# A change to a kernel

A Trainium2 kernel in raw Bass. Each change is traced through the code before it is run; then its result is given, and at the end why.

## The inputs

From the reference program:

~~~python
kernel_name = 'mk_gnn_preln_d4_gnn_r32_31e075'
~~~

The reference program's inputs, by name, type and shape:

~~~text
x: float32 [3125, 128]
src: int32 [50000]
dst: int32 [50000]
L0_gnn_W_lin: float32 [128, 128]
L0_gnn_W_agg: float32 [128, 128]
L1_gnn_W_l1: float32 [256, 128]
L1_gnn_b_l1: float32 [256]
L1_gnn_W_r1: float32 [256, 128]
L1_gnn_W_l2: float32 [256, 256]
L1_gnn_b_l2: float32 [256]
L1_gnn_W_r2: float32 [256, 256]
L1_gnn_res1_W: float32 [256, 128]
L1_gnn_res1_b: float32 [256]
L1_gnn_res2_W: float32 [256, 128]
L1_gnn_res2_b: float32 [256]
L1_gnn_fc1_W: float32 [256, 256]
L1_gnn_fc1_b: float32 [256]
L1_gnn_fc2_W: float32 [256, 256]
L1_gnn_fc2_b: float32 [256]
L1_gnn_fc3_W: float32 [128, 256]
L1_gnn_fc3_b: float32 [128]
L2_gnn_W_self: float32 [128, 128]
L2_gnn_b_self: float32 [128]
L2_gnn_W_nei: float32 [128, 128]
L2_gnn_b_nei: float32 [128]
L3_gnn_W: float32 [128, 128]
L3_gnn_W_self: float32 [128, 128]
L3_gnn_a_in: float32 [4, 64]
L3_gnn_a_out: float32 [4, 64]
L3_gnn_bias: float32 [128]
L3_gnn_ln_gamma: float32 [128]
L3_gnn_ln_beta: float32 [128]
~~~

## The kernel

This version passes the check below. Parts that the changes do not touch are left out, as marked.

~~~python
from contextlib import ExitStack
import numpy as np
import concourse.bass as bass
from concourse import mybir
F32 = mybir.dt.float32
F16 = mybir.dt.float16
BF16 = mybir.dt.bfloat16
I32 = mybir.dt.int32
ALU = mybir.AluOpType
ACT = mybir.ActivationFunctionType
AX_X = mybir.AxisListType.X
P = 128
N_NODES, N_EDGES, D = 3125, 50000, 128
TILES = -(-N_NODES // P)
NP_ = TILES * P
TAIL = N_NODES - (TILES - 1) * P
EP = 125
EC = N_EDGES // EP
GROUP = 8
CHUNKS = -(-(N_EDGES // P + TILES) // (2 * GROUP)) * 2 * GROUP
STEPS = CHUNKS // (2 * GROUP)
SLOTS = 2 * GROUP
BLK = 400
NBLK = NP_ // BLK
HEADS, HD = 4, 32
H1 = 256
SC = 4 * HEADS
SPLIT = 3
NEG_BIG = -float(2.0 ** 100)
BANK = 512
DEG_COL = NP_
C_ID, C_TRI, C_TRII, C_IOTA, C_ONE, C_MASK = 0, 128, 256, 384, 384 + CHUNKS, 384 + CHUNKS + 128
# ... lines 33 to 37 left out
W_AT = {}
# ... lines 39 to 54 left out
def gnn_kernel(nc, edges, x_in, consts, weights, bias_cols, bias_rows, attn, out, dbg=None):
    with ExitStack() as ctx:
        def sb(name, shape, dt=F32):
            return ctx.enter_context(nc.sbuf_tensor(name, shape, dt))
        def sem(name):
            return ctx.enter_context(nc.semaphore(name))
        def dram(name, shape):
            return nc.dram_tensor(name, shape, F32, kind="Internal").ap()
        PS = ctx.enter_context(nc.psum_tensor("PS", [P, 8 * BANK], F32))
        cst = sb("cst", [P, C_ALL])
        ident, tri, tri_incl = cst[:, C_ID:C_ID + P], cst[:, C_TRI:C_TRI + P], cst[:, C_TRII:C_TRII + P]
        iota = cst[:, C_IOTA:C_IOTA + CHUNKS]
        ones = cst[:, C_ONE:C_ONE + P]
        neg_mask = cst[:, C_MASK:C_MASK + 1]
        W = sb("W", [P, W_ALL])
        bcol = sb("bcol", [P, B_ALL])
        brow = sb("brow", [P, ROWS, D])
        x = sb("x", [P, TILES, D])
        h = sb("h", [P, TILES, D])
        hT = sb("hT", [P, NP_])
        big = sb("big", [P, 16000])
        rdeg = sb("rdeg", [P, NP_])
        idx = sb("idx", [P, 2, CHUNKS], I32)
# ... lines 78 to 84 stand in the diff
        h1T = big[:, 0:6400].rearrange("p (c n) -> p c n", c=2)
        agg2T = big[:, 6400:12800].rearrange("p (c n) -> p c n", c=2)
        h1N = agg2T[:, 0, :].rearrange("p (t f) -> p t f", t=TILES)
        bcol_m1 = sb("bcol_m1", [P, B_ALL])
        chunk_tile = sb("chunk_tile", [P, 2, CHUNKS])
        attn_sb = sb("attn_sb", [P, SC])
        Wx = sb("Wx", [P, SC])
        score = sb("score", [P, TILES, SC])
        parts = sb("parts", [P, 2, TILES, SPLIT * HEADS])
        rT = sb("rT", [TILES, 2, HEADS, P])
        pick = sb("pick", [P, HEADS, P], BF16)
        big_id = sb("big_id", [P, P], BF16)
# ... lines 97 to 102 stand in the diff
        er = big[:, 9984:13312].rearrange("p (q k) -> p q k", q=2 * HEADS)
        ex = big[:, 13312:14976].rearrange("p (h k) -> p h k", h=HEADS)
        sender = hT[:, 0:1664].rearrange("p (h k) -> p h k", h=HEADS)
        reset = hT[:, 1664:1664 + 2 * CHUNKS].rearrange("p (a k) -> p a k", a=2)
        OHb = OH[:, :, :].bitcast(BF16)[:, :, 0:P]
        idxbuf = sb("idxbuf", [P, 2, GROUP], I32)
        zeros = sb("zeros", [P, BANK], BF16)
        st = sb("st", [P, 8, TILES])
        eps = sb("eps", [P, 2])
        masks = big[0:EP, 0:TILES * EC // 2].bitcast(BF16)
        scan = big[0:EP, TILES * EC // 2:TILES * EC // 2 * 3]
        scan_cmp = big[0:TILES, 15000:15000 + 2 * CHUNKS].rearrange("p (a b) -> p a b", a=2)
# ... lines 115 to 121 stand in the diff
        cnt_i = sb("cnt_i", [P, 2, TILES], I32)
        col = sb("col", [TILES, 4])
        col_i = sb("col_i", [TILES, 2], I32)
# ... lines 125 to 135 stand in the diff
        loaded_w = sem("loaded_w")
        loaded_b = sem("loaded_b")
        dve_step = sem("dve_step")
# ... lines 139 to 154 left out
        landed = [sem(f"landed{i}") for i in range(SLOTS)]
        oh_ready = sem("oh_ready")
        used = [sem(f"used{i}") for i in range(2)]
        round_done = sem("round_done")
# ... lines 159 to 195 left out
        mr_ready = sem("mr_ready")
        oh_again = sem("oh_again")
        ohT_summed = sem("ohT_summed")
        ohT_ready = sem("ohT_ready")
        er_summed = sem("er_summed")
        er_ready = sem("er_ready")
        arg_ready = sem("arg_ready")
        ex_ready = sem("ex_ready")
        scaled_ready = sem("scaled_ready")
# ... lines 205 to 207 left out
        dve_link = linker(nc.vector, dve_step)
        act_link = linker(nc.scalar, act_step)
        block = ctx.enter_context(nc.Block())
        def sort_dve(v, d):
            k_i, o_i = e_i[:, 1 - d, :], e_i[:, d, :]
            a, b, lo, hi, tl = (ev_f[:, i, :] for i in range(5))
# ... lines 214 to 233 left out
            v.tensor_tensor(n, end, before, ALU.subtract).then_inc(counts_ready, 1)
# ... lines 235 to 256 left out
            dve_link(v.tensor_copy(col[:, 1:2], PS[0:TILES, 2 * BANK:2 * BANK + 1]))
            dve_link(v.tensor_tensor(col[:, 2:3], col[:, 1:2], col[:, 0:1], ALU.subtract))
            past, since = scan_cmp[:, 0, :], scan_cmp[:, 1, :]
            v.tensor_scalar(past, iota[0:TILES, :], col[:, 1:2], None, ALU.is_ge).then_inc(bounds_ready, 1)
            v.wait_ge(bounds_ready, d + 1)
            dve_link(v.tensor_scalar(since, iota[0:TILES, :], col[:, 2:3], None, ALU.is_ge))
            dve_link(v.scalar_tensor_tensor(tile_sel[:, d, :], past, neg_mask[0:TILES, :], since, ALU.mult, ALU.add))
            v.wait_ge(tiles_summed, d + 1)
            v.tensor_copy(chunk_tile[:, d, :], PS[:, 3 * BANK:3 * BANK + CHUNKS])
            dve_link(v.tensor_copy(tile_off[0:1, d, :], PS[0:1, 3 * BANK:3 * BANK + CHUNKS]))
            def where_group(i, g, wait):
                if wait is not None:
# ... lines 269 to 277 stand in the diff
                where_group(0, g, 2 * NG * d if d else None)
            with v.Fori(1, NG) as i:
                for g in range(2):
# ... lines 281 to 283 left out
            dve_link(v.tensor_copy(lo_f, PS[:, 4 * BANK:4 * BANK + CHUNKS]))
            dve_link(v.scalar_tensor_tensor(p_i[:, 0, :], PS[:, 5 * BANK:5 * BANK + CHUNKS], 1024.0, lo_f,
                                            ALU.mult, ALU.add))
            dve_link(v.tensor_scalar(idx[:, d, :], p_i[:, 0, :], 8, None, ALU.arith_shift_right))
            dve_link(v.tensor_scalar(p_i[:, 1, :], p_i[:, 0, :], 255, None, ALU.bitwise_and))
            v.tensor_scalar(key[:, d, :], p_i[:, 1, :], -1.0, None, ALU.add).then_inc(sorted_ready, 1)
            v.wait_ge(sorted_ready, d + 1)
        def sort_pe(t, d):
# ... lines 292 to 295 left out
            t.matmul(PS[0:TILES, BANK:BANK + 1], n, ones[0:EP, 0:1], start=True, stop=True).then_inc(counts_summed, 1)
            t.wait_ge(chunks_ready, d + 1)
            t.matmul(PS[0:TILES, 2 * BANK:2 * BANK + 1], tri_incl[0:TILES, 0:TILES], col[:, 0:1],
                     start=True, stop=True).then_inc(chunks_summed, 1)
            t.wait_ge(bounds_ready, d + 1)
            t.matmul(PS[:, 3 * BANK:3 * BANK + CHUNKS], ones[0:TILES - 1, :], scan_cmp[0:TILES - 1, 0, :],
                     start=True, stop=True).then_inc(tiles_summed, 1)
            for k in (4, 5):
                t.matmul(PS[:, k * BANK:k * BANK + CHUNKS], zeros[:, 0:P], zeros[:, 0:CHUNKS], start=True, stop=False,
                         skip_group_check=True)
            NG = EC // (2 * U)
            def perm_group(i, g):
# ... lines 308 to 314 stand in the diff
            with t.Fori(0, NG) as i:
                for g in range(2):
                    perm_group(i, g)
            t.wait_ge(perm_used, 2 * NG * (d + 1))
            t.nop().then_inc(perm_done, 1)
        def base(r):
            return r * STEPS
        def round_act(a, r, d):
            def step(i, half, first):
                if r or not first:
                    a.wait_ge(used[half], base(r) + i)
                c = bass.ds(i * SLOTS + half * GROUP, GROUP)
                a.copy(idxbuf[:, half, :], idx[:, d, c]).then_inc(idx_ready, 1)
            for half in range(2):
                step(0, half, True)
            with a.Fori(1, STEPS) as i:
                for half in range(2):
                    step(i, half, False)
        def round_pool(p, r, table, width=D):
            def step(i):
                for half in range(2):
                    p.wait_ge(idx_ready, 2 * (base(r) + i) + half + 1)
                    p.sem_inc(gathers_begun)
                    for j in range(GROUP):
                        s = half * GROUP + j
                        p.indirect_dma_start(out=G[:, s, 0:width], out_offset=None, in_=table[:, :],
                                             in_offset=bass.IndirectOffsetOnAxis(ap=idxbuf[:, half, j:j + 1], axis=0)) \
                            .then_inc(landed[s], 16)
            with p.Fori(0, STEPS) as i:
                step(i)
        def round_dve(v, r, d, op=ALU.is_equal):
            def step(i, half, first):
                if r or not first:
                    v.wait_ge(used[half], base(r) + i)
                c = bass.ds(i * SLOTS + half * GROUP, GROUP)
                v.tensor_tensor(OH[:, half * GROUP:(half + 1) * GROUP, :],
                                iota[:, 0:P].unsqueeze(1).to_broadcast([P, GROUP, P]),
                                key[:, d, c].unsqueeze(2).to_broadcast([P, GROUP, P]), op).then_inc(oh_ready, 1)
            for half in range(2):
                step(0, half, True)
# ... lines 355 to 363 stand in the diff
            for k in range(7):
                t.matmul(PS[:, k * BANK:(k + 1) * BANK], zeros[:, 0:P], zeros[:, 0:BANK], start=True, stop=False,
                         skip_group_check=True)
        def add_to(t, where, lhsT, rhs):
            return t.matmul(where, lhsT, rhs, start=False, stop=True, skip_group_check=True)
        def round_pe(t, r, d, degrees):
# ... lines 370 to 381 stand in the diff
            for half in range(2):
                t.wait_ge(used[half], base(r + 1))
            t.drain().then_inc(round_done, 1)
        def bc(a, n):
            return a.unsqueeze(2).to_broadcast([P, a.shape[1], n])
        def norm_dve(v, n, relu):
            src = x if relu else h
            dve_link(v.tensor_reduce(st[:, 0, :], src[:, :, :], AX_X, ALU.add))
            dve_link(v.tensor_scalar(st[:, 0, :], st[:, 0, :], 1.0 / D, None, ALU.mult))
            dve_link(v.tensor_tensor(h[:, :, :], src[:, :, :], bc(st[:, 0, :], D), ALU.subtract))
            dve_link(v.tensor_tensor(scr, h[:, :, :], h[:, :, :], ALU.mult))
# ... lines 393 to 400 left out
        def norm_act(a, n):
            a.wait_ge(var_ready, n + 1)
            a.activation(st[:, 2, :], st[:, 1, :], ACT.Sqrt, bias=eps[:, 0:1], scale=1.0 / D).then_inc(std_ready, 1)
        def transposes_pe(t, src_of, sem_):
            for k in range(TILES):
                last = t.transpose(PS[:, k * P:(k + 1) * P], src_of(k), ident)
            last.then_inc(sem_, 1)
        def node_major(t, pairs, sem_):
            for k in range(TILES):
                for n, (act_T, w) in enumerate(pairs):
                    last = t.matmul(PS[:, k * P:(k + 1) * P], act_T[:, k * P:(k + 1) * P], w,
                                    start=(n == 0), stop=(n == len(pairs) - 1))
            last.then_inc(sem_, 1)
        def wt(name, c=0, width=P):
            at = W_AT[name] + c
            return W[:, at:at + width]
        def agg_dve(v, r, dst, degrees, exact_one):
            v.wait_ge(round_done, r + 1)
            if degrees:
# ... lines 420 to 427 left out
                v.tensor_tensor(h[:, :, :], ident.unsqueeze(1).to_broadcast([P, TILES, P]), bc(st[:, 5, :], P),
                                ALU.mult).then_inc(diag_ready, 1)
                v.wait_ge(rdeg_summed, n + 1)
                dve_link(v.tensor_copy(rdeg[:, :], PS[:, 0:NP_]))
                v.tensor_tensor(dst, dst, rdeg[:, :], ALU.mult).then_inc(agg_ready, 1)
            else:
                v.tensor_tensor(dst, PS[:, 0:NP_], rdeg[:, :], ALU.mult).then_inc(agg_ready, 1)
        def rdeg_pe(t, n):
            t.wait_ge(diag_ready, n)
            hf = h[:, :, :].rearrange("p t f -> p (t f)")
            for a0 in range(0, NP_, BANK):
                a1 = min(a0 + BANK, NP_)
                last = t.matmul(PS[:, a0:a1], ones, hf[:, a0:a1], start=True, stop=True)
            last.then_inc(rdeg_summed, 1)
        def ps2(bank):
            return PS[:, bank * BANK:(bank + 2) * BANK].rearrange("p (c n) -> p c n", c=2)[:, :, 0:BLK]
        def lin_pe(t, bank, terms, sem_=None):
            for ob in range(2):
                o = PS[:, (bank + ob) * BANK:(bank + ob) * BANK + BLK]
                for n, (name, c, rhs) in enumerate(terms):
                    last = t.matmul(o, wt(name, c * H1 + ob * P), rhs, start=(n == 0), stop=(n == len(terms) - 1))
            if sem_ is not None:
                last.then_inc(sem_, 1)
        def elu_act(a, n, X, bname):
            a.wait_ge(lin_ready, n)
            for ob in range(2):
                last = a.activation(blk[:, X, 0, ob, :], PS[:, (2 * X + ob) * BANK:(2 * X + ob) * BANK + BLK], ACT.Exp,
                                    bias=bcol[:, BCOL[bname] + ob:BCOL[bname] + ob + 1])
            last.then_inc(exp_ready, 1)
        def elu_dve(v, n, X, bname, dest, res=None):
            v.wait_ge(exp_ready, n)
            e, o = blk[:, X, 0, :, :], blk[:, X, 1, :, :]
            for ob in range(2):
                last = v.tensor_scalar(o[:, ob, :], PS[:, (2 * X + ob) * BANK:(2 * X + ob) * BANK + BLK],
                                bcol_m1[:, BCOL[bname] + ob:BCOL[bname] + ob + 1], -1.0, ALU.add, ALU.max)
            last.then_inc(clipped, 1)
# ... lines 464 to 469 left out
            for ob in range(2):
                at = (4 + 2 * X + ob) * BANK
                c = BCOL[res[0]] + ob
                last = v.scalar_tensor_tensor(dest[:, ob, :], PS[:, at:at + BLK], bcol[:, c:c + 1], e[:, ob, :],
                                              ALU.add, ALU.add)
            last.then_inc(act_done, 1)
# ... lines 476 to 507 left out
        def sage1_dve(v):
            with v.Fori(0, PAIRS) as i:
                for X in range(2):
                    elu_dve(v, 2 * i + 1 + X, X, "b_l1", h1T[:, :, cols(i, X)])
        def chain_dve(v):
            with v.Fori(0, PAIRS) as i:
                for X in range(2):
                    elu_dve(v, 8 + 6 * i + X + 1, X, "b_l2", blk[:, X, 1, :, :], ("res1", 4 * i + X + 1))
                for X in range(2):
                    elu_dve(v, 8 + 6 * i + 2 + X + 1, X, "fc1", blk[:, X, 1, :, :])
# ... lines 518 to 538 stand in the diff
                step(i, True)
            step(STEPS - 1, False)
        def top_pe(t, r, d):
            with t.Fori(0, STEPS) as i:
                for half in range(2):
                    n = 2 * (STEPS * d + i) + half
                    for j in range(GROUP):
# ... lines 546 to 552 stand in the diff
                    for j in range(GROUP):
                        s = half * GROUP + j
                        bank = (j % 4) * BANK
                        t.wait_ge(reduced, n * GROUP + j + 1)
                        t.matmul(PS[:, bank:bank + BANK], OHb[:, s, :],
                                 big_id[:, :].unsqueeze(1).to_broadcast([P, HEADS, P]), start=True, stop=False,
                                 skip_group_check=True)
                        for hd in range(HEADS):
                            last = t.matmul(PS[:, bank + hd * P:bank + (hd + 1) * P], pick[:, hd, :], sT[:, s, :],
                                            start=False, stop=True, skip_group_check=True)
                        last.then_inc(masked_ready, 1)
                    t.nop().then_inc(used[half], 1)
            for half in range(2):
                t.wait_ge(used[half], base(r + 1))
            t.drain().then_inc(round_done, 1)
        def top_dve(v, r, d):
            with v.Fori(0, STEPS) as i:
                for half in range(2):
                    n = 2 * (STEPS * d + i) + half
                    v.wait_ge(used[half], base(r) + i)
                    c = bass.ds(i * SLOTS + half * GROUP, GROUP)
                    v.tensor_tensor(OHb[:, half * GROUP:(half + 1) * GROUP, :],
                                    iota[:, 0:P].unsqueeze(1).to_broadcast([P, GROUP, P]),
                                    key[:, d, c].unsqueeze(2).to_broadcast([P, GROUP, P]), ALU.not_equal) \
                        .then_inc(oh_ready, 1)
                    for j in range(GROUP):
                        v.wait_ge(masked_ready, n * GROUP + j + 1)
                        bank = (j % 4) * BANK
                        v.tensor_reduce(cmax[:, :, bass.ds(i * SLOTS + half * GROUP + j, 1)].rearrange("p h k -> p (h k)"),
                                        PS[:, bank:bank + BANK].rearrange("p (h e) -> p h e", h=HEADS), AX_X, ALU.max) \
                            .then_inc(reduced, 1)
        def flat(a):
            return a.rearrange("p h k -> p (h k)")
        def guard_dve(v, d):
# ... lines 587 to 592 left out
            for hd in range(HEADS):
                v.tensor_tensor_scan(mr[:, hd, :], reset[:, 0, :], cmax[:, hd, :], NEG_BIG, ALU.add, ALU.max)
                last = v.tensor_tensor_scan(mr[:, HEADS + hd, ::-1], reset[:, 1, ::-1], cmax[:, hd, ::-1], NEG_BIG,
                                            ALU.add, ALU.max)
            dve_link(last)
            dve_link(v.tensor_tensor(cmax, mr[:, 0:HEADS, :], mr[:, HEADS:, :], ALU.max))
            v.wait_ge(recv_summed, d + 1)
            recv = PS[:, 0:4 * BANK].rearrange("p (h k) -> p h k", h=HEADS)[:, :, 0:CHUNKS]
            v.tensor_copy(mr[:, HEADS:, :], recv)
            dve_link(v.tensor_tensor(mr[:, 0:HEADS, :], recv, cmax, ALU.add))
            v.scalar_tensor_tensor(mr[:, 0:HEADS, :], mr[:, 0:HEADS, :], 0.2, mr[:, 0:HEADS, :], ALU.mult, ALU.max) \
                .then_inc(mr_ready, 1)
            v.tensor_tensor(sender, sE[:, :, 0:HEADS].rearrange("p k h -> p h k"),
# ... lines 606 to 625 stand in the diff
            v.tensor_scalar(ex, ex, 0.0, None, ALU.min).then_inc(arg_ready, 1)
        def guard_pe(t, d):
            t.wait_ge(reduced, 4 + CHUNKS * (d + 1))
            for hd in range(HEADS):
# ... lines 630 to 694 stand in the diff
            dve_link(v.reciprocal(rden[:, 1, :], den))
            hv = h[:, :, :].rearrange("p t (h f) -> p (t h) f", h=HEADS)
            dve_link(v.tensor_tensor(hv, PS[:, 0:NP_].rearrange("p (n f) -> p n f", f=HD),
                                     rden[:, 1, :].unsqueeze(2).to_broadcast([P, n, HD]), ALU.mult))
# ... lines 699 to 705 stand in the diff
        def table_rows(name):
            return T[name].rearrange("(t p) f -> p t f", p=P)
        @block.sync
        def _(sp):
            sp.dma_start(e_i[:, :, :], edges.rearrange("k (p j) -> p k j", p=EP)).then_inc(loaded_edges, 16)
            sp.dma_start(cst[:, :], consts).then_inc(loaded_consts, 16)
            sp.wait_ge(x_cleared, 1)
            with sp.Fori(0, TILES - 1) as i:
                sp.dma_start(x[:, bass.ds(i, 1), :].rearrange("p t f -> p (t f)"), x_in[bass.ds(i * P, P), :]) \
                    .then_inc(loaded_x, 16)
            sp.dma_start(x[0:TAIL, TILES - 1, :], x_in[(TILES - 1) * P:N_NODES, :]).then_inc(loaded_x, 16)
            sp.dma_start(W[:, :], weights).then_inc(loaded_w, 16)
            sp.dma_start(bcol[:, :], bias_cols).then_inc(loaded_b, 16)
            sp.dma_start(brow[:, :, :], bias_rows.unsqueeze(0).to_broadcast([P, ROWS, D])).then_inc(loaded_b, 16)
            sp.dma_start(attn_sb[:, :], attn).then_inc(loaded_b, 16)
            sp.wait_ge(h_ready, 1)
            sp.dma_start(table_rows("h0"), h[:, :, :]).then_inc(table["h0"], 16)
            sp.wait_ge(h_ready, 2)
            sp.dma_start(table_rows("h1"), h[:, :, :]).then_inc(table["h1"], 16)
            sp.wait_ge(h1_ready, 1)
            sp.dma_start(table_rows("g0"), h[:, :, :]).then_inc(table["g0"], 16)
            sp.wait_ge(h1_ready, 2)
            sp.dma_start(table_rows("g1"), h1N).then_inc(table["g1"], 16)
# ... lines 729 to 738 stand in the diff
            sp.dma_start(out[(TILES - 1) * P:N_NODES, :], x[0:TAIL, TILES - 1, :]).then_inc(stored, 16)
            sp.wait_ge(stored, 32)
        @block.gpsimd
        def _(p):
            p.memset(x[:, TILES - 1, :], 0.0).then_inc(x_cleared, 1)
            p.memset(zeros[:, :], 0.0)
            p.memset(sT[:, :, :], 0.0)
            p.memset(eps[:, :], 1e-5).then_inc(zeros_ready, 1)
# ... lines 747 to 762 stand in the diff
            v.wait_ge(zeros_ready, 1)
            norm_dve(v, 0, True)
            v.wait_ge(hT_ready, 1)
# ... lines 766 to 770 left out
            def row(a):
                return a.unsqueeze(1).to_broadcast([P, TILES, D])
            ps3 = PS[:, 0:NP_].rearrange("p (t f) -> p t f", t=TILES)
# ... lines 774 to 777 left out
            v.nop().then_inc(sumsq_ready, 1)
# ... lines 779 to 787 left out
            v.sem_inc(act_done, 2)
            sage1_dve(v)
            v.wait_ge(h1_ready, 2)
            for k in range(2):
                round_dve(v, 2 + k, 0)
                v.wait_ge(table["g1"], 16)
# ... lines 794 to 812 left out
            for d in range(2):
# ... lines 814 to 816 left out
                for k in range(SPLIT):
                    part = parts[:, d, :, k * HEADS:(k + 1) * HEADS]
                    dve_link(v.tensor_copy(ph, rest))
                    dve_link(v.tensor_copy(part, ph))
                    if k < SPLIT - 1:
                        dve_link(v.tensor_tensor(left, rest, part, ALU.subtract))
                        rest = left
            v.nop().then_inc(parts_ready, 1)
# ... lines 825 to 827 left out
            dve_link(v.tensor_tensor(comb, ps3, row(brow[:, ROW["L3_bias"], :]), ALU.add))
            v.nop().then_inc(self_ready, 1)
            v.wait_ge(rT_summed, 1)
# ... lines 831 to 843 stand in the diff
            dve_link(v.tensor_tensor(h[:, :, :], h[:, :, :], row(brow[:, ROW["beta"], :]), ALU.add))
            v.tensor_tensor(x[:, :, :], x[:, :, :], h[:, :, :], ALU.add).then_inc(x_final, 1)
        @block.tensor
        def _(t):
# ... lines 848 to 851 left out
            t.matmul(PS[:, 7 * BANK:7 * BANK + SC], wt("L3_WT"), attn_sb[:, :], start=True, stop=True) \
# ... lines 853 to 894 left out
            for k in range(TILES):
                last = t.matmul(PS[:, 7 * BANK + k * SC:7 * BANK + (k + 1) * SC], hT[:, k * P:(k + 1) * P], Wx[:, :],
                                start=True, stop=True)
            last.then_inc(score_summed, 1)
# ... lines 899 to 902 left out
            for d in range(2):
                for hd in range(HEADS):
                    at = (d * HEADS + hd) * P
# ... lines 906 to 916 stand in the diff
            def copy_hT(n):
                a.wait_ge(hT_summed, n)
                a.copy(hT[:, :], PS[:, 0:NP_]).then_inc(hT_ready, 1)
            a.wait_ge(wx_summed, 1)
            a.copy(Wx[:, :], PS[:, 7 * BANK:7 * BANK + SC]).then_inc(wx_ready, 1)
# ... lines 922 to 924 left out
            round_act(a, 0, 0)
            a.wait_ge(out0_summed, 1)
            a.activation(h[:, :, :], PS[:, 0:NP_].rearrange("p (t f) -> p t f", t=TILES), ACT.Square) \
# ... lines 928 to 938 left out
            for k in range(2):
                round_act(a, 2 + k, 0)
# ... lines 941 to 946 left out
            copy_hT(3)
            round_act(a, 4, 1)
            norm_act(a, 3)
# ... lines 950 to 958 stand in the diff
    c[:, C_ID:C_ID + P] = np.eye(P)
    c[:, C_TRI:C_TRI + P] = np.triu(np.ones((P, P)), 1)
    c[:, C_TRII:C_TRII + P] = np.triu(np.ones((P, P)), 0)
    c[:, C_IOTA:C_IOTA + CHUNKS] = np.arange(CHUNKS)
    c[:, C_ONE:C_ONE + P] = 1.0
    c[:TILES - 1, C_MASK] = -1.0
    for part in range(SPLIT):
        for hd in range(HEADS):
            c[part * HEADS + hd, C_PICK + hd * P:C_PICK + (hd + 1) * P] = 1.0
# ... lines 968 to 982 left out
    for n, at in BCOL.items():
# ... lines 984 to 992 left out
def kernel(**inp):
# ... lines 994 to 998 left out
    rows = ["L1_gnn_fc3_b", "L2_gnn_b_self", "L2_gnn_b_nei", "L3_gnn_bias", "L3_gnn_ln_gamma", "L3_gnn_ln_beta"]
# ... lines 1000 to 1008 left out
~~~

## The check

Each version is built for the chip and then run in the instruction-level simulator with its race detector on. The run must end, and the outputs must be finite and agree with the reference within bounds. A version can fail by a data race, a semaphore race, a deadlock, NaN or inf, wrong values, a read of memory that it has not written, or a refusal by the build. The simulator fills memory that was never written with NaN and refuses most reads of bytes that still belong to an earlier tile. The race detector takes semaphore waits and drains, with what follows from them, as order. Queue order serves between TensorE's matmuls and transposes, except in the row-tile case below; on another engine it does not order a compute instruction's write after an earlier compute instruction's read, whatever the distance. It also counts as data races, when nothing orders them, two engines on one PSUM bank and 32-partition quadrant, reads included; two matmuls from different row tiles of one tiling mode into one bank and quadrant; and two Pool instructions in which different Q7 cores both read or both write the same 16 partitions, the cores being counted from each operand's start partition. A wait on an engine's compute instruction covers its earlier compute instructions. Most reads of SBUF or PSUM bytes last written under another tensor's name are refused, padding included.

## Change 1, to the kernel above

~~~diff
--- before.py
+++ after.py
@@ -78,7 +78,7 @@
         key = sb("key", [P, 2, CHUNKS])
         tile_off = sb("tile_off", [1, 2, CHUNKS], I32)
         tile_sel = sb("tile_sel", [TILES, 2, CHUNKS])
-        G = sb("G", [P, SLOTS, D])
+        G = sb("G", [P, SLOTS, D + SPLIT * HEADS])
         OH = sb("OH", [P, SLOTS, P])
         aggT = big[:, 12800:16000]
         scr = big[:, 12800:16000].rearrange("p (t f) -> p t f", t=TILES)
@@ -97,6 +97,11 @@
         sT = sb("sT", [P, SLOTS, P], BF16)
         part_h = sb("part_h", [P, TILES * HEADS], BF16)
         comb = rdeg[:, :].rearrange("p (t f) -> p t f", t=TILES)
+        mrb = big[:, 0:4992].bitcast(BF16).rearrange("p (s q k) -> p s q k", s=SPLIT, q=2 * HEADS)
+        ohT = G[:, :, :].rearrange("p s f -> p (s f)")[:, 0:GROUP * P].bitcast(BF16) \
+            .rearrange("p (g j e) -> p g j e", g=2, j=GROUP)
+        RING2 = 4
+        ring2 = big[:, 0:RING2 * GROUP * D].rearrange("p (b j f) -> p b j f", b=RING2, j=GROUP)
         sE = big[:, 0:4992].rearrange("p (k c) -> p k c", c=SPLIT * HEADS)
         cmax = big[:, 4992:6656].rearrange("p (h k) -> p h k", h=HEADS)
         mr = big[:, 6656:9984].rearrange("p (q k) -> p q k", q=2 * HEADS)
@@ -115,7 +120,7 @@
         cmp_f = big[:, 0:2 * CHUNKS].rearrange("p (a b) -> p a b", a=2)
         cmp_i = big[:, 2 * CHUNKS:4 * CHUNKS].bitcast(I32).rearrange("p (a b) -> p a b", a=2)
         e_i = sb("e_i", [EP, 2, EC], I32)
-        ev_i = G[0:EP, 0:12, :].bitcast(I32).rearrange("p a b -> p (a b)")[:, 0:3 * EC] \
+        ev_i = G[0:EP, 0:12, 0:].bitcast(I32).rearrange("p a b -> p (a b)")[:, 0:3 * EC] \
             .rearrange("p (a b) -> p a b", a=3)
         ev_f = OH[0:EP, 0:16, :].rearrange("p a b -> p (a b)")[:, 0:5 * EC].rearrange("p (a b) -> p a b", a=5)
         cnt = sb("cnt", [P, 6, TILES])
@@ -125,11 +130,12 @@
         iota_h = sb("iota_h", [P, CHUNKS], F16)
         U = 4
         work = sb("work", [P, 2 * U * CHUNKS + U * P])
-        A = work[0:EP, 0:2 * U * CHUNKS].bitcast(F16).rearrange("p (g j k c) -> p g j k c", g=2, j=U, k=2)
-        B = work[0:EP, 2 * U * CHUNKS:].bitcast(F16).rearrange("p (g j c) -> p g j c", g=2, j=U)
+        A = work[0:EP, 0:U * CHUNKS].bitcast(F16).rearrange("p (g j c) -> p g j c", g=2, j=U)
+        B = work[0:EP, U * CHUNKS:U * (CHUNKS + 2 * P)].bitcast(F16).rearrange("p (g j k c) -> p g j k c", g=2, j=U, k=2)
         blk = work[:, 0:8 * BLK].rearrange("p (x o c n) -> p x o c n", x=2, o=2, c=2)
-        T = {n: dram(f"T_{n}", [NP_, D]) for n in ("h0", "h1", "g0", "g1", "h2", "proj")}
-        T_sc = [dram(f"T_sc{d}", [NP_, SPLIT * HEADS]) for d in range(2)]
+        T = {n: dram(f"T_{n}", [NP_, D]) for n in ("h0", "h1", "g0", "g1", "h2")}
+        T_att = [dram(f"T_att{d}", [NP_, D + SPLIT * HEADS]) for d in range(2)]
+        spill = [dram(f"spill{d}", [P, CHUNKS * D]) for d in range(2)]
         loaded_edges = sem("loaded_edges")
         loaded_consts = sem("loaded_consts")
         loaded_x = sem("loaded_x")
@@ -269,9 +275,10 @@
                     v.wait_ge(perm_used, wait)
                 for j in range(U):
                     c = bass.ds(i * (2 * U) + g * U + j, 1)
-                    v.tensor_scalar(A[:, g, j, 0, :], iota_h[0:EP, :], a[:, c], lo[:, c], ALU.is_equal, ALU.mult)
-                    v.tensor_scalar(A[:, g, j, 1, :], iota_h[0:EP, :], a[:, c], hi[:, c], ALU.is_equal, ALU.mult)
-                    last = v.tensor_scalar(B[:, g, j, :], iota_h[0:EP, 0:P], b[:, c], None, ALU.is_equal)
+                    v.tensor_scalar(A[:, g, j, :], iota_h[0:EP, :], a[:, c], None, ALU.is_equal)
+                    v.tensor_scalar(B[:, g, j, 0, :], iota_h[0:EP, 0:P], b[:, c], lo[:, c], ALU.is_equal, ALU.mult)
+                    last = v.tensor_scalar(B[:, g, j, 1, :], iota_h[0:EP, 0:P], b[:, c], hi[:, c], ALU.is_equal,
+                                           ALU.mult)
                 last.then_inc(where_ready, 1)
             NG = EC // (2 * U)
             for g in range(2):
@@ -308,7 +315,7 @@
                 t.wait_ge(where_ready, 2 * NG * d + 2 * i + g + 1)
                 for j in range(U):
                     for k in range(2):
-                        last = t.matmul(PS[:, (4 + k) * BANK:(4 + k) * BANK + CHUNKS], B[:, g, j, :], A[:, g, j, k, :],
+                        last = t.matmul(PS[:, (4 + k) * BANK:(4 + k) * BANK + CHUNKS], B[:, g, j, k, :], A[:, g, j, :],
                                         start=False, stop=True, skip_group_check=True)
                 last.then_inc(perm_used, 1)
                 return last
@@ -355,9 +362,8 @@
             with v.Fori(1, STEPS) as i:
                 for half in range(2):
                     step(i, half, False)
-        def load_tiles(t, d, i, half):
-            c = bass.ds(i * SLOTS + half * GROUP, GROUP)
-            regs = [t.alloc_register(f"off{half}_{j}_{nc.next_id()}") for j in range(GROUP)]
+        def load_tiles(t, d, c):
+            regs = [t.alloc_register(f"off{j}_{nc.next_id()}") for j in range(GROUP)]
             t.load(regs, tile_off[0:1, d, c])
             return [t.snap(g, min_val=0, max_val=TILES - 1) for g in regs]
         def clear_psum(t):
@@ -370,12 +376,12 @@
             clear_psum(t)
             with t.Fori(0, STEPS) as i:
                 for half in range(2):
-                    tiles = load_tiles(t, d, i, half)
+                    tiles = load_tiles(t, d, bass.ds(i * SLOTS + half * GROUP, GROUP))
                     t.wait_ge(oh_ready, 2 * (base(r) + i) + half + 1)
                     for j in range(GROUP):
                         s = half * GROUP + j
                         t.wait_ge(landed[s], 16 * (base(r) + i + 1))
-                        last = add_to(t, PS[:, bass.ds(tiles[j] * P, P)], G[:, s, :], OH[:, s, :])
+                        last = add_to(t, PS[:, bass.ds(tiles[j] * P, P)], G[:, s, 0:D], OH[:, s, :])
                         if degrees:
                             last = add_to(t, PS[:, bass.ds(tiles[j] + DEG_COL, 1)], OH[:, s, :], ones[:, 0:1])
                     last.then_inc(used[half], 1)
@@ -518,21 +524,23 @@
                 for X in range(2):
                     elu_dve(v, 8 + 6 * i + 4 + X + 1, X, "fc2", agg2T[:, :, cols(i, X)], ("res2", 4 * i + 2 + X + 1))
         def top_act(a, r, d):
-            def indices(i, half):
+            def indices(i, half, spills=None):
                 c = bass.ds(i * SLOTS + half * GROUP, GROUP)
                 a.wait_ge(used[half], base(r) + i)
+                if spills is not None:
+                    a.wait_ge(spilled[half], spills)
                 a.copy(idxbuf[:, half, :], idx[:, d, c]).then_inc(idx_ready, 1)
             def step(i, more):
                 for half in range(2):
                     a.wait_ge(sT_summed, 2 * (STEPS * d + i) + half + 1)
                     c = bass.ds(i * SLOTS + half * GROUP, GROUP)
-                    a.copy(sE[:, c, :], G[:, half * GROUP:(half + 1) * GROUP, 0:SPLIT * HEADS])
+                    a.copy(sE[:, c, :], G[:, half * GROUP:(half + 1) * GROUP, D:])
                     at = (4 + 2 * half) * BANK
                     a.copy(sT[0:SPLIT * HEADS, half * GROUP:(half + 1) * GROUP, :],
                            PS[0:SPLIT * HEADS, at:at + GROUP * P].rearrange("p (j e) -> p j e", j=GROUP)) \
                         .then_inc(sT_ready, 1)
                     if more:
-                        indices(i + 1, half)
+                        indices(i + 1, half, 16 * (STEPS * d + i + 1))
             for half in range(2):
                 indices(0, half)
             with a.Fori(0, STEPS - 1) as i:
@@ -546,7 +554,7 @@
                         s = half * GROUP + j
                         t.wait_ge(landed[s], 16 * (base(r) + i + 1))
                         at = (4 + 2 * half) * BANK + j * P
-                        last = t.transpose(PS[0:SPLIT * HEADS, at:at + P], G[:, s, 0:SPLIT * HEADS], ident)
+                        last = t.transpose(PS[0:SPLIT * HEADS, at:at + P], G[:, s, D:], ident)
                     last.then_inc(sT_summed, 1)
                     t.wait_ge(oh_ready, 2 * (base(r) + i) + half + 1)
                     t.wait_ge(sT_ready, n + 1)
@@ -606,20 +614,34 @@
                             sE[:, :, HEADS:2 * HEADS].rearrange("p k h -> p h k"), ALU.add).then_inc(mr_ready, 1)
             v.wait_ge(mr_ready, 2 * d + 2)
             dve_link(v.tensor_tensor(sender, sender, sE[:, :, 2 * HEADS:].rearrange("p k h -> p h k"), ALU.add))
-            with v.Fori(0, STEPS) as i:
-                for half in range(2):
-                    n = 2 * (STEPS * d + i) + half
-                    v.wait_ge(er_ready, n + 1)
-                    c = bass.ds(i * SLOTS + half * GROUP, GROUP)
-                    v.tensor_tensor(OH[:, half * GROUP:(half + 1) * GROUP, :],
-                                    iota[:, 0:P].unsqueeze(1).to_broadcast([P, GROUP, P]),
-                                    key[:, d, c].unsqueeze(2).to_broadcast([P, GROUP, P]), ALU.is_equal) \
-                        .then_inc(oh_again, 1)
-                    v.wait_ge(er_summed, n + 1)
-                    at = (4 + half) * BANK
-                    v.tensor_copy(er[:, :, c], PS[:, at:at + 8 * GROUP].rearrange("p (k q) -> p q k", q=8)) \
-                        .then_inc(er_ready, 1)
-            v.wait_ge(er_ready, 1 + 2 * STEPS * (d + 1))
+            for k in range(SPLIT):
+                dve_link(v.tensor_copy(mrb[:, k, :, :], mr))
+                if k < SPLIT - 1:
+                    dve_link(v.tensor_tensor(mr, mr, mrb[:, k, :, :], ALU.subtract))
+            v.nop().then_inc(mrb_ready, 1)
+            def one_hot(i, half, n):
+                v.wait_ge(ohT_summed, n)
+                for j in range(GROUP):
+                    c = bass.ds(i * SLOTS + half * GROUP + j, 1)
+                    last = v.tensor_scalar(OHb[:, half * GROUP + j, :], iota_h[:, 0:P], key[:, d, c], None, ALU.is_equal)
+                last.then_inc(oh_again, 1)
+            def take(i, half, n):
+                v.wait_ge(er_summed, n + 1)
+                c = bass.ds(i * SLOTS + half * GROUP, GROUP)
+                at = (4 + half) * BANK
+                v.tensor_copy(er[:, :, c], PS[:, at:at + 8 * GROUP].rearrange("p (k q) -> p q k", q=8)) \
+                    .then_inc(er_ready, 1)
+            n0 = 2 * STEPS * d
+            one_hot(0, 0, n0 + 1 if d else 1)
+            with v.Fori(0, STEPS - 1) as i:
+                one_hot(i, 1, n0 + 2 * i + 1)
+                take(i, 0, n0 + 2 * i)
+                one_hot(i + 1, 0, n0 + 2 * i + 2)
+                take(i, 1, n0 + 2 * i + 1)
+            one_hot(STEPS - 1, 1, n0 + 2 * (STEPS - 1) + 1)
+            take(STEPS - 1, 0, n0 + 2 * (STEPS - 1))
+            take(STEPS - 1, 1, n0 + 2 * (STEPS - 1) + 1)
+            v.wait_ge(er_ready, 2 + 2 * STEPS * (d + 1))
             dve_link(v.tensor_tensor(ex, sender, er[:, HEADS:, :], ALU.add))
             dve_link(v.scalar_tensor_tensor(ex, ex, 0.2, ex, ALU.mult, ALU.max))
             dve_link(v.tensor_tensor(ex, ex, er[:, 0:HEADS, :], ALU.subtract))
@@ -630,65 +652,99 @@
                 last = t.matmul(PS[:, hd * BANK:hd * BANK + CHUNKS], rT[:, d, hd, :], tile_sel[:, d, :],
                                 start=True, stop=True)
             last.then_inc(recv_summed, 1)
-            t.wait_ge(mr_ready, 2 * d + 2)
-            with t.Fori(0, STEPS) as i:
-                for half in range(2):
-                    n = 2 * (STEPS * d + i) + half
-                    t.wait_ge(oh_again, n + 1)
-                    for j in range(GROUP):
-                        at = 2 * half * BANK + j * P
-                        last = t.transpose(PS[:, at:at + P], OH[:, half * GROUP + j, :], ident)
-                    last.then_inc(ohT_summed, 1)
-                    t.wait_ge(ohT_ready, n + 1)
-                    for j in range(GROUP):
-                        at = (4 + half) * BANK + 8 * j
-                        k = bass.ds(i * SLOTS + half * GROUP + j, 1)
-                        last = t.matmul(PS[:, at:at + 8], G[:, half * GROUP + j, :],
-                                        mr[:, :, k].rearrange("p q k -> p (q k)"), start=True, stop=True)
-                    last.then_inc(er_summed, 1)
+            t.wait_ge(mrb_ready, d + 1)
+            n0 = 2 * STEPS * d
+            def turn(half, n):
+                t.wait_ge(oh_again, n + 1)
+                bank = PS[:, 2 * half * BANK:(2 * half + 1) * BANK].bitcast(BF16)
+                for j in range(GROUP):
+                    last = t.transpose(bank[:, j * P:(j + 1) * P], OHb[:, half * GROUP + j, :], ident_b[:, :])
+                last.then_inc(ohT_summed, 1)
+            def take(i, half, n):
+                t.wait_ge(ohT_ready, n + 1)
+                t.wait_ge(er_ready, n + 1)
+                for j in range(GROUP):
+                    at = (4 + half) * BANK + 8 * j
+                    k = bass.ds(i * SLOTS + half * GROUP + j, 1)
+                    for part in range(SPLIT):
+                        last = t.matmul(PS[:, at:at + 8], ohT[:, half, j, :],
+                                        mrb[:, part, :, k].rearrange("p q k -> p (q k)"), start=(part == 0),
+                                        stop=(part == SPLIT - 1))
+                last.then_inc(er_summed, 1)
+            turn(0, n0)
+            with t.Fori(0, STEPS - 1) as i:
+                turn(1, n0 + 2 * i + 1)
+                take(i, 0, n0 + 2 * i)
+                turn(0, n0 + 2 * i + 2)
+                take(i, 1, n0 + 2 * i + 1)
+            turn(1, n0 + 2 * STEPS - 1)
+            take(STEPS - 1, 0, n0 + 2 * STEPS - 2)
+            take(STEPS - 1, 1, n0 + 2 * STEPS - 1)
         def guard_act(a, d):
+            for half in range(2):
+                a.wait_ge(spilled[half], 16 * STEPS * (d + 1))
             with a.Fori(0, STEPS) as i:
                 for half in range(2):
                     n = 2 * (STEPS * d + i) + half
-                    a.wait_ge(ohT_summed, n + 1)
-                    at = 2 * half * BANK
-                    a.copy(G[:, half * GROUP:(half + 1) * GROUP, :],
-                           PS[:, at:at + GROUP * P].rearrange("p (j e) -> p j e", j=GROUP)).then_inc(ohT_ready, 1)
+                    a.wait_ge(ohT_summed, n + 2)
+                    bank = PS[:, 2 * half * BANK:(2 * half + 1) * BANK].bitcast(BF16)
+                    a.copy(ohT[:, half, :, :], bank.rearrange("p (j e) -> p j e", j=GROUP)).then_inc(ohT_ready, 1)
             a.wait_ge(arg_ready, d + 1)
             a.activation(ex, ex, ACT.Exp).then_inc(ex_ready, 1)
-        def weighted_dve(v, r, d):
+        LAPS = 2 * STEPS // RING2
+        def spill_sp(sp, r, d):
+            with sp.Fori(0, STEPS) as i:
+                for half in range(2):
+                    for j in range(GROUP):
+                        sp.wait_ge(landed[half * GROUP + j], 16 * (base(r) + i + 1))
+                    c = bass.ds((i * SLOTS + half * GROUP) * D, GROUP * D)
+                    sp.dma_start(spill[d][:, c].rearrange("p (j f) -> p j f", j=GROUP),
+                                 G[:, half * GROUP:(half + 1) * GROUP, 0:D]).then_inc(spilled[half], 16)
+            for half in range(2):
+                sp.wait_ge(spilled[half], 16 * STEPS * (d + 1))
+        def back_sp(sp, d):
+            sp.wait_ge(ex_ready, d + 1)
+            with sp.Fori(0, LAPS) as i:
+                for b in range(RING2):
+                    sp.wait_ge(weighed, 2 * STEPS * d + RING2 * i + b + 1)
+                    c = bass.ds((i * RING2 + b) * (GROUP * D), GROUP * D)
+                    sp.dma_start(ring2[:, b, :, :].rearrange("p j f -> p (j f)"), spill[d][:, c]) \
+                        .then_inc(back[b], 16)
+        def weighted_dve(v, d):
             v.wait_ge(ex_ready, d + 1)
-            with v.Fori(0, STEPS) as i:
-                for half in range(2):
-                    v.wait_ge(used[half], base(r) + i)
-                    c = bass.ds(i * SLOTS + half * GROUP, GROUP)
+            with v.Fori(0, LAPS) as i:
+                for b in range(RING2):
+                    half = b % 2
+                    n = 2 * STEPS * d + RING2 * i + b
+                    v.wait_ge(weighed, n + RING2 - 1)
+                    c = bass.ds((i * RING2 + b) * GROUP, GROUP)
                     v.tensor_tensor(OH[:, half * GROUP:(half + 1) * GROUP, :],
                                     iota[:, 0:P].unsqueeze(1).to_broadcast([P, GROUP, P]),
                                     key[:, d, c].unsqueeze(2).to_broadcast([P, GROUP, P]), ALU.is_equal) \
-                        .then_inc(oh_ready, 1)
-                    for j in range(GROUP):
-                        v.wait_ge(landed[half * GROUP + j], 16 * (base(r) + i + 1))
-                    g = G[:, half * GROUP:(half + 1) * GROUP, :].rearrange("p j (h f) -> p j h f", h=HEADS)
+                        .then_inc(oh_third, 1)
+                    v.wait_ge(back[b], 16 * (LAPS * d + i + 1))
+                    g = ring2[:, b, :, :].rearrange("p j (h f) -> p j h f", h=HEADS)
                     v.tensor_tensor(g, g, ex[:, :, c].rearrange("p h k -> p k h").unsqueeze(3)
                                     .to_broadcast([P, GROUP, HEADS, HD]), ALU.mult).then_inc(scaled_ready, 1)
-        def weighted_pe(t, r, d):
+        def weighted_pe(t, d):
             clear_psum(t)
-            with t.Fori(0, STEPS) as i:
-                for half in range(2):
-                    tiles = load_tiles(t, d, i, half)
-                    t.wait_ge(scaled_ready, 2 * (STEPS * d + i) + half + 1)
+            with t.Fori(0, LAPS) as i:
+                for b in range(RING2):
+                    c = bass.ds((i * RING2 + b) * GROUP, GROUP)
+                    tiles = load_tiles(t, d, c)
+                    t.wait_ge(oh_third, 2 * STEPS * d + RING2 * i + b + 1)
+                    t.wait_ge(scaled_ready, 2 * STEPS * d + RING2 * i + b + 1)
                     for j in range(GROUP):
-                        s = half * GROUP + j
-                        add_to(t, PS[:, bass.ds(tiles[j] * P, P)], OH[:, s, :], G[:, s, :])
-                        k = bass.ds(i * SLOTS + s, 1)
+                        s = (b % 2) * GROUP + j
+                        add_to(t, PS[:, bass.ds(tiles[j] * P, P)], OH[:, s, :], ring2[:, b, j, :])
+                        k = bass.ds((i * RING2 + b) * GROUP + j, 1)
                         last = add_to(t, PS[:, bass.ds(tiles[j] * HEADS + DEG_COL, HEADS)], OH[:, s, :],
                                       ex[:, :, k].rearrange("p h k -> p (h k)"))
-                    last.then_inc(used[half], 1)
-            for half in range(2):
-                t.wait_ge(used[half], base(r + 1))
-            t.drain().then_inc(round_done, 1)
-        def weighted_out_dve(v, r, d):
-            v.wait_ge(round_done, r + 1)
+                    last.then_inc(weighed, 1)
+            t.wait_ge(weighed, RING2 + 2 * STEPS * (d + 1))
+            t.drain().then_inc(weighted_done, 1)
+        def weighted_out_dve(v, d):
+            v.wait_ge(weighted_done, d + 1)
             n = TILES * HEADS
             den = rden[:, 0, :]
             dve_link(v.tensor_scalar(den, PS[:, DEG_COL:DEG_COL + n], 1e-8, None, ALU.add))
@@ -699,7 +755,14 @@
             dve_link(v.tensor_tensor(comb, comb, h[:, :, :], ALU.add))
             v.nop().then_inc(den_ready, 1)
         elu_done = sem("elu_done")
-        table = {n: sem(f"table_{n}") for n in ("h0", "h1", "g0", "g1", "h2", "proj", "sc")}
+        mrb_ready = sem("mrb_ready")
+        oh_third = sem("oh_third")
+        weighed = sem("weighed")
+        weighted_done = sem("weighted_done")
+        spilled = [sem(f"spilled{i}") for i in range(2)]
+        back = [sem(f"back{i}") for i in range(RING2)]
+        ident_b = sb("ident_b", [P, P], BF16)
+        table = {n: sem(f"table_{n}") for n in ("h0", "h1", "g0", "g1", "h2", "att")}
         clipped = sem("clipped")
         rden = sb("rden", [P, 2, TILES * HEADS])
         rowsum = sb("rowsum", [P, D])
@@ -729,10 +792,14 @@
             sp.wait_ge(h_ready, 3)
             sp.dma_start(table_rows("h2"), h[:, :, :]).then_inc(table["h2"], 16)
             sp.wait_ge(proj_ready, 1)
-            sp.dma_start(table_rows("proj"), h[:, :, :]).then_inc(table["proj"], 16)
             sp.wait_ge(parts_ready, 1)
             for d in range(2):
-                sp.dma_start(T_sc[d].rearrange("(t p) f -> p t f", p=P), parts[:, d, :, :]).then_inc(table["sc"], 16)
+                rows = T_att[d].rearrange("(t p) f -> p t f", p=P)
+                sp.dma_start(rows[:, :, 0:D], h[:, :, :]).then_inc(table["att"], 16)
+                sp.dma_start(rows[:, :, D:], parts[:, d, :, :]).then_inc(table["att"], 16)
+            for d in range(2):
+                spill_sp(sp, 5 + d, d)
+                back_sp(sp, d)
             sp.wait_ge(x_final, 1)
             sp.dma_start(out[0:(TILES - 1) * P, :].rearrange("(t p) f -> p t f", p=P), x[:, 0:TILES - 1, :]) \
                 .then_inc(stored, 16)
@@ -747,16 +814,15 @@
             for r, name in enumerate(("h0", "h1", "g0", "g1", "h2")):
                 p.wait_ge(table[name], 16)
                 round_pool(p, r, T[name])
-            p.wait_ge(table["proj"], 16)
-            p.wait_ge(table["sc"], 32)
+            p.wait_ge(table["att"], 64)
             for d in range(2):
-                round_pool(p, 5 + 2 * d, T_sc[d], SPLIT * HEADS)
-                round_pool(p, 6 + 2 * d, T["proj"])
+                round_pool(p, 5 + d, T_att[d], D + SPLIT * HEADS)
         @block.vector
         def _(v):
             v.wait_ge(loaded_edges, 16)
             v.wait_ge(loaded_consts, 16)
             dve_link(v.tensor_copy(iota_h[:, :], iota))
+            dve_link(v.tensor_copy(ident_b[:, :], ident))
             dve_link(v.tensor_scalar(big_id[:, :], ident, NEG_BIG, None, ALU.mult))
             dve_link(v.tensor_copy(pick[:, :, :], cst[:, C_PICK:C_ALL].rearrange("p (h m) -> p h m", h=HEADS)))
             v.wait_ge(loaded_x, 16 * TILES)
@@ -831,13 +897,13 @@
             v.tensor_copy(rT[:, :, :, :], PS[0:TILES, 0:2 * HEADS * P].rearrange("p (d h e) -> p d h e", d=2, h=HEADS)) \
                 .then_inc(rT_ready, 1)
             v.sem_inc(reduced, 4)
-            v.sem_inc(er_ready, 1)
+            v.sem_inc(er_ready, 2)
             for d in range(2):
-                top_dve(v, 5 + 2 * d, d)
-                v.wait_ge(round_done, 6 + 2 * d)
+                top_dve(v, 5 + d, d)
+                v.wait_ge(round_done, 6 + d)
                 guard_dve(v, d)
-                weighted_dve(v, 6 + 2 * d, d)
-                weighted_out_dve(v, 6 + 2 * d, d)
+                weighted_dve(v, d)
+                weighted_out_dve(v, d)
             dve_link(v.tensor_copy(h[:, :, :], comb))
             norm_dve(v, 4, False)
             dve_link(v.tensor_tensor(h[:, :, :], h[:, :, :], row(brow[:, ROW["gamma"], :]), ALU.mult))
@@ -906,11 +972,13 @@
                     last = t.transpose(PS[0:TILES, at:at + P], score[:, :, 8 * d + HEADS + hd], ident)
             last.then_inc(rT_summed, 1)
             t.wait_ge(rT_ready, 1)
+            t.sem_inc(ohT_summed, 1)
+            t.sem_inc(weighed, RING2)
             for d in range(2):
-                top_pe(t, 5 + 2 * d, d)
+                top_pe(t, 5 + d, d)
                 guard_pe(t, d)
                 t.wait_ge(ex_ready, d + 1)
-                weighted_pe(t, 6 + 2 * d, d)
+                weighted_pe(t, d)
                 t.wait_ge(den_ready, d + 1)
         @block.scalar
         def _(a):
@@ -950,9 +1018,8 @@
             copy_hT(4)
             a.wait_ge(rT_ready, 1)
             for d in range(2):
-                top_act(a, 5 + 2 * d, d)
+                top_act(a, 5 + d, d)
                 guard_act(a, d)
-                round_act(a, 6 + 2 * d, d)
             norm_act(a, 4)
 def pack_consts():
     c = np.zeros((P, C_ALL), np.float32)
~~~

### Trace

1. The diff in order.
 - `G` becomes [P, 16, 140].
 - New views: `mrb` (big 0:4992 as BF16), `ohT` (first 1024 words of `G` as BF16), `ring2` (big 0:4096).
 - `ev_i` is taken from the wider `G`.
 - `A`/`B` swap the weighted side; `perm_group` follows.
 - `T_att` and `spill` replace "proj" and `T_sc`.
 - `load_tiles` takes `c`; `add_to` in `round_pe` reads `G[:, s, 0:D]`.
 - `top_act`/`top_pe` read scores at `D:`; `top_act` also waits on `spilled`.
 - `guard_*` become a pipeline on BF16 one-hots, with `mrb_ready`, `oh_again`, `ohT_summed`, `ohT_ready`, `er_summed`, `er_ready`.
 - `spill_sp` and `back_sp` are new; `weighted_*` run on `weighed`, `oh_third`, `back`, `weighted_done`.
 - Rounds are renumbered 5+d, and `ident_b` is added.

2. Sizes. 50000//128 = 390, plus 25 is 415, so CHUNKS = 416, STEPS = 26, LAPS = 13.
 - `mrb`: 3·8·416 = 9984 BF16 in 4992 words.
 - `ohT`: 2·8·128 = 2048 BF16 in 1024 words.
 - `A`: 2·4·416 = 3328 F16 in 1664 words. `B`: 2·4·2·128 = 2048 F16 in the 1024 words from 1664 to 2688, inside 3840.
 - `ev_i`: 12·140 = 1680, and 1200 are taken.

 All shapes fit. SBUF grows by 768 + 256 bytes per partition. `W_ALL` is defined in lines left out, so the total cannot be formed.

3. Permutation. `A` is now the chunk one-hot (125×416), and `B` the slot one-hot times lo or hi (125×128). The product is still one value per (slot, chunk); the output stays [128, 416] in banks 4 and 5. Both operands are F16, as before.

4. Tables. Are both halves of `T_att` written before a gather? Four DMAs raise "att" to 64, and Pool has `p.wait_ge(table["att"], 64)`. Columns 0:128 and 128:140 are disjoint. Could `h` change under these DMAs? The next printed write of `h` is in `weighted_out_dve`, behind gathers that follow the 64. Lines 825–827 are left out; nothing printed there writes `h`.

5. Top round, slot reuse. `indices(i + 1, half, 16 * (STEPS * d + i + 1))`:
 - At d=0, i=0 it waits spilled ≥ 16, the spill of step 0.
 - At i=24 it waits 400.
 - At d=1, i=0 it waits 16·27 = 432, the first spill of d=1.

 The first indices of d=1 have no such wait, but `guard_act` already waited 16·26 = 416. `used` starts d=1 at base(6) = 156, exactly what top round 5 leaves. `oh_ready` and `idx_ready` are raised by rounds 5 and 6 only, so their counts agree too. Each `landed[s]` and `spilled[half]` has one DMA in flight.

6. ACT writes `ohT` over `G` bytes that ACT itself read for `sE`; queue order would not cover this write after read. The later sT copy increments `sT_ready`, PE waits on it, and PE's later transposes raise `ohT_summed`, which ACT awaits. The spill's reads of `G` are closed by `a.wait_ge(spilled[half], 16 * STEPS * (d + 1))`.

7. `mrb` over `sE`. The last reads of `sE` are the two sender sums; the first is covered by the `mr_ready` wait, the second by `dve_link`. Each split copy and subtraction is linked before `v.nop().then_inc(mrb_ready, 1)`. The nop alone would signal nothing, but the link waits come first. Three BF16 parts carry fp32's 24 bits, and the one-hot is exact, so `er` keeps its values. NEG_BIG-sized entries fit BF16's exponent.

8. One-hot pipeline, m = chunk number. `ohT_summed` starts at 1 and `er_ready` at 2.
 - DVE, m=0 waits 1 and m=1 waits 1. m=2 waits 2, so transposes of m=0 are done. m=51 waits 51, so those of 49 are done.
 - PE runs turn 0, turn 1, take 0, turn 2, take 1. Turn 2 rewrites bank 0 after take 0 saw `ohT_ready` ≥ 1, which means ACT has read it.
 - ACT for m waits m+2, so turn m is complete. Take m−2 precedes turn m on PE, and the skill's TensorE page says MATMULs complete in program order; the old `ohT` half is free.
 - PE take m waits `er_ready` ≥ m+1, so DVE has taken m−2 from bank 4+half.
 - The tail is turn 51, take 50, take 51; DVE ends at 2+52 = 54. For d=1, m=52 waits `er_ready` 53 and `ohT_summed` 53, both reached.

 Does it deadlock? DVE issues hot 0, hot 1, take 0; PE needs hot 0 and hot 1 before take 0, and ACT needs turn 0. No cycle arises.

9. PSUM in that loop. Transposes use banks 0 and 2, `er` banks 4 and 5; the handshakes keep engines apart per bank. A BF16 transpose fills 8·128 = 1024 elements, one bank, unit step, even runs: the form the Trainium skill's PSUM page gives as landing at its own addresses. Each j-group in bank 4 finishes its three parts before the next `start` clears bits, so no open sum is lost. ACT may read BF16 from PSUM.

10. `ident_b` is written by DVE at its start, linked, and PE reaches it behind `mrb_ready`. `iota_h` exists before any one-hot; 0..127 are exact in F16.

11. `ring2` over `mrb`. SP waits `ex_ready`, which follows `arg_ready`, all `er_ready`, hence all PE reads of `mrb`. DRAM read after write is closed by `spill_sp`'s final `spilled` waits.

12. Ring counts. `weighed` starts at 4.
 - SP lap 0 waits b+1 ≤ 4. Lap 1, b=0 waits 5: chunk 0 done. Lap 12, b=3 waits 52: chunk 47 done.
 - d=1, lap 0 waits 53..56 and 56 is reached.
 - DVE chunk n waits n+3, so n−2 is done and its `OH` half is free.
 - `back[b]` wants 16·(13d+i+1), with one DMA per buffer in flight.
 - PE waits `oh_third` and `scaled_ready` at n+1. Its end waits 4+52(d+1).

13. Next direction. ACT rewrites `sE` (over `ring2`) only after `sT_summed` 53, which PE raises after `t.wait_ge(den_ready, d + 1)`. Gathers may start early, but `G` is no longer read in the weighted phase. SP enters `spill_sp(1)` after its last `back_sp(0)` issue, so no engine is stranded.

14. Registers. `weighted_pe` now calls `load_tiles` four times per trip, with eight values live at a time in each use. How names map to physical registers is not printed, so this remains a residual doubt, like space.

15. Weighing. No count, overlap or operand fails on the printed lines. The riskiest new access is ACT's write of `ohT` into `G` while PE still reads the other chunks; it is closed by `a.wait_ge(ohT_summed, n + 2)` with PE's turn-after-take order. The forecast is a pass, with SBUF space and PE registers as the remaining risks.

Verdict before the run: it passes the check (chance of passing: 80 in 100).

### Result

The version passed the check.

## Why change 1 passed

A near version failed with a data race:

~~~text
RaceCondition: Single-core race (core 0)
WRITE(G) without proper synchronization with prior op READ(G) that updates spilled0 to 416, but this WRITE only waited on spilled0 >= 400. The prior op is SDMA packets on HWDGE queue of SP (qSPDynamicHW) engines 0,1,2,3,4,5,6,7,8,9,10,11,12,13,14,15 (#90 on engine 0).
Prior Instruction I-117 :  SP DMACopy out=[dt.float32@spill0_set:R[SP_tmp_115][[53248, 128], [128, 8], [1, 128]], R64[SP_bcreg1_lo:SP_bcreg1_hi]] in=[dt.float32@G_set:[[2240, 128], [140, 8], [1, 128]], R64[SP_bcreg1_lo:SP_bcreg1_hi]] queue=qSPDynamicHW mode=Copy oob_is_err=True cce_op=AluOpType.bypass single_packet=False ant_dge_precooked=True  update:S[spilled0]+=16
[cut]
~~~

From that version to this one:

~~~diff
--- before.py
+++ after.py
@@ -682,4 +682,6 @@
             take(STEPS - 1, 1, n0 + 2 * STEPS - 1)
         def guard_act(a, d):
+            for half in range(2):
+                a.wait_ge(spilled[half], 16 * STEPS * (d + 1))
             with a.Fori(0, STEPS) as i:
                 for half in range(2):
~~~

The easiest place to break is the reuse of `G`. In `guard_act`, ACT writes `ohT`, the first 1024 words per partition of `G`. At 140 words a slot these lie in slots 0 to 7, exactly the half whose spill DMAs raise `spilled[0]`. The last wait on `spilled` that ACT makes in `top_act` comes from `indices(i + 1, half, 16 * (STEPS * d + i + 1))` at i = 24, d = 0, which is 400. The spill of step 25 brings the count to 416, and nothing else makes ACT wait for it.

The line that keeps this right is `a.wait_ge(spilled[half], 16 * STEPS * (d + 1))`, which is 16·26 = 416 for d = 0. The near version differs only by lacking that loop. Its message names the SP copy that reads `G` with stride 140 into `spill0` and updates `spilled0` to 416, against a write that "only waited on spilled0 >= 400". The part of the message shown does not print the writer; it is likely the first `a.copy(ohT[:, half, :, :], ...)`.

The rule comes from the check and the message: a compute instruction's write must be ordered after every earlier read of its bytes by semaphore waits or drains, with what follows from them; here ACT's write waits for the count of the last spill of each half. The Trainium skill's DMA page agrees that only the full completion count shows a DMA finished. The waits on both halves also cover the first gathers of d = 1 into their slots, which have no spill wait of their own.

On a chip. No chip run of this version is shown, and a pass in the simulator leaves that open.

The trace in hindsight. The forecast was right. Step 6 decided it, closing the spill's reads of `G` with the same line that the near version lacks; step 5 had already computed 400 and 416. Step 15 ranks another guard, `ohT_summed`, as the riskiest, though step 6 holds the one that a run shows failing.

One false claim: step 5, "`oh_ready` and `idx_ready` are raised by rounds 5 and 6 only". `round_dve` and `round_act` raise them in rounds 0 to 4 too, 52 each per round, 260 by the start of round 5; the waits count from `base(r)`, so the conclusion stands.

Steps 2 and 14 left SBUF space and PE registers open; the build settles both. Step 4 leaned on left-out lines, as it said.

To carry over. When a new view reuses a buffer that DMAs are still reading out, compute the semaphore count of the last of those DMAs and check that the writer waits for it; an in-loop wait that runs one step behind stops one DMA short.
